# A change to a kernel

A Trainium2 kernel in raw Bass. Each change is traced through the code before it is run; then its result is given, and at the end why.

## The inputs

From the reference program:

~~~python
kernel_name = 'mk_prb_d1_jaxref_r8_c470a9'
~~~

The reference program's inputs, by name, type and shape:

~~~text
L0_attn_x: float32 [16, 512, 128]
L0_attn_Wq: float32 [128, 1024]
L0_attn_Wk: float32 [128, 1024]
L0_attn_Wv: float32 [128, 1024]
L0_attn_Wo: float32 [1024, 128]
L0_attn_bo: float32 [128]
L0_attn_rel_pos_bias: float32 [16, 128]
L0_ffn_wqkv: float32 [2, 128, 1536]
L0_ffn_q_scale: float32 [2, 64]
L0_ffn_k_scale: float32 [2, 64]
L0_ffn_wo: float32 [2, 512, 128]
L0_ffn_ln_g: float32 [2, 128]
L0_ffn_ln_b: float32 [2, 128]
L0_ffn_w1: float32 [2, 128, 682]
L0_ffn_b1: float32 [2, 682]
L0_ffn_w2: float32 [2, 341, 128]
L0_ffn_b2: float32 [2, 128]
~~~

## The kernel

This version passes the check below. Parts that the changes do not touch are left out, as marked.

~~~python
import numpy as np
import concourse.bass as bass
from concourse import mybir
from contextlib import ExitStack
F32 = mybir.dt.float32
F32R = mybir.dt.float32r
ALU = mybir.AluOpType
ACT = mybir.ActivationFunctionType
AX = mybir.AxisListType
P = 128
B, T, D = 16, 512, 128
TT = T // P
NT = B * TT
H, DH = 16, 64
HP = H // 2
HD = H * DH
# ... lines 17 to 19 left out
LN_EPS = 1e-5
FH = 8
FI = FH * DH
FC = FI // P
WIN = 64
HID = 341
CH = [128, 128, 85]
DEPTH = 2
LOFF = [0, 128, 384, 768]
LSZ = 1280
# ... lines 30 to 36 stand in the diff
    return b * per + k
def pair_slots(eng, slot, extra=0):
    for b in range(B):
        for p in range(HP):
            slot(b, p, b % 2)
    for p in range(extra):
        slot(B, p, 0)
def has_scores(b):
    return not isinstance(b, int) or b < B
def has_next(b):
    return not isinstance(b, int) or b < B - 1
def lagging(b, p, par, lag):
    if p >= lag:
        out = (b, p - lag, par)
    elif isinstance(b, int) and b == 0:
        return None
    else:
        out = (b - 1, p - lag + HP, 1 - par)
    return None if isinstance(out[0], int) and out[0] >= B else out
def leading(b, p, par):
    if not has_scores(b) or (p == HP - 1 and not has_next(b)):
# ... lines 58 to 72 stand in the diff
    xf, ident, bank = c["xf"], c["ident"], c["bank"]
    with ExitStack() as ctx:
        def sb(name, shape, dt=F32):
            return ctx.enter_context(nc.sbuf_tensor(name, shape, dt))
        def sem(name):
            return ctx.enter_context(nc.semaphore(name))
        wq_hi, wq_lo = sb("wq_hi", [P, HD], F32R), sb("wq_lo", [P, HD], F32R)
        wk_hi, wk_lo = sb("wk_hi", [P, HD], F32R), sb("wk_lo", [P, HD], F32R)
        wv_hi, wv_lo = sb("wv_hi", [P, HD], F32R), sb("wv_lo", [P, HD], F32R)
        wo = sb("wo_pairs", [P, HP, D])
        bo_b = sb("bo_b", [P, D])
        bias_tab = sb("bias_tab", [P, H, T])
# ... lines 85 to 89 left out
        xb = sb("xb", [P, 2, TT, D])
        yacc = sb("yacc", [P, TT, D])
        xn = sb("xn", [P, TT, D])
        xT_hi, xT_lo = sb("xT_hi", [P, 2, T], F32R), sb("xT_lo", [P, 2, T], F32R)
        q_hi, q_lo = sb("q_hi", [P, 2, T], F32R), sb("q_lo", [P, 2, T], F32R)
        k_hi, k_lo = sb("k_hi", [P, 2, T], F32R), sb("k_lo", [P, 2, T], F32R)
        v = sb("v", [P, TT, HD])
        L = sb("L", [P, RING, 2, LSZ])
        nmax = sb("nmax", [P, RING, 2, TT])
        rsum = sb("rsum", [P, RING, 2, TT])
        rinv = sb("rinv", [P, RING, 2, TT])
        PT = sb("PT", [P, 5, T])
        o = sb("o", [P, 4, T])
        Lf = L[:].rearrange("p r h k -> p (r h k)")
        raw = Lf[:, 0:3 * HD]
# ... lines 105 to 113 stand in the diff
        s_bo = sem("bo_loaded")
        s_rel = sem("rel_loaded")
        s_ext = sem("ext_built")
        s_extd = sem("ext_in_dram")
        s_hank = [sem(f"hankel_loaded{n}") for n in range(4)]
        s_flip = sem("flip_built")
        s_tabp = sem("table_product_done")
        s_tab = sem("bias_tab_near")
        s_far = sem("bias_tab_far")
        s_whi = [sem("wq_hi_out"), sem("wk_hi_out"), sem("wv_hi_out")]
# ... lines 124 to 137 left out
        s_XT, s_XTh, s_XTl = sem("xT_done"), sem("xT_hi_out"), sem("xT_lo_out")
        s_q, s_qh, s_ql = sem("q_done"), sem("q_hi_out"), sem("q_lo_out")
        s_k, s_kh, s_kl = sem("k_done"), sem("k_hi_out"), sem("k_lo_out")
        s_V, s_Ve = sem("v_done"), sem("v_out")
        s_S = [sem("scores_a_done"), sem("scores_b_done")]
        s_L = sem("logits_done")
        s_E = sem("exp_done")
# ... lines 145 to 147 left out
        s_C = {"D": sem("probsT_out_dve"), "A": sem("probsT_out_act")}
        s_PV = [sem("pv_a_done"), sem("pv_b_done")]
        s_O = sem("heads_out")
        s_Y = sem("y_done")
        s_Ya = sem("y_added")
# ... lines 153 to 156 left out
        def copy_fill(eng, copy, engine, tail, k, how=()):
            hb, h, _ = tail
            n = (T, T, T, T, T)[k]
            eng.wait_ge(s_T, at(hb, 5 * HP, 5 * h + k + 1))
            for a in range(2):
                eng.wait_ge(s_PV[a], at(hb, HP, h))
            copy(PT[:, k, 0:n], ps_t[(h + k) % 2][:, 0:n], *how).then_inc(s_C[engine], 1)
        @block.sync
        def _(sp):
            def weight(n, W):
                sp.dma_start(raw[:, n * HD:n * HD + HD], W).then_inc(s_w[n], 16)
            def hankel_rows(n):
                sp.dma_start(hankel[:, 4 * n:4 * n + 4, :],
# ... lines 170 to 181 left out
            sp.dma_start(wo[:], Wo.rearrange("(c p) n -> p c n", p=P)).then_inc(s_wo, 16)
            def turn(b, par):
                if not isinstance(b, int) or b < B - 2:
                    sp.wait_ge(s_Ya, at(b, HP, 2))
                    sp.dma_start(xb[:, par], xv[:, bass.ds(b * TT + 2 * TT, TT), :]).then_inc(s_x[par], 16)
                for half in range(2):
                    sp.wait_ge(s_Ya, at(b, HP, 7 + half))
                    sp.dma_start(ov[:, bass.ds(b * TT + 2 * half, 2), :],
                                 yacc[:, 2 * half:2 * half + 2, :]).then_inc(s_out[half], 16)
            for b in range(B):
                turn(b, b % 2)
            for half in range(2):
                sp.wait_ge(s_out[half], 16 * B)
        @block.gpsimd
        def _(pool):
            nc.gpsimd.memset(ident[:], 0.0).then_inc(s_id0, 1)
            nc.gpsimd.memset(flip, 0.0).then_inc(s_id0, 1)
# ... lines 199 to 202 left out
            nc.gpsimd.affine_select(out=flip, in_=flip, compare_op=ALU.not_equal, fill=1.0, base=1 - P,
# ... lines 204 to 208 left out
            def keep(b, par):
# ... lines 210 to 212 left out
                nc.gpsimd.tensor_tensor(xb[:, par], xb[:, par], bo_b[:].unsqueeze(1).to_broadcast([P, TT, D]),
                                        ALU.add).then_inc(s_xbo, 1)
            def far(n):
                pool.wait_ge(s_tab, n + 1)
                two = bias_tab[:, 2 * n:2 * n + 2, :]
                nc.gpsimd.tensor_copy(two[:, :, 0:T - 2 * P],
                                      two[:, :, T - 2 * P:T - 2 * P + 1].to_broadcast([P, 2, T - 2 * P])).then_inc(s_far, 1)
# ... lines 220 to 228 left out
            def slot(b, p, par):
                if isinstance(b, int) and b == 0 and p < 2:
                    for n in range(3 * p + 2, 3 * p + 5):
                        far(n)
                before = lagging(b, p, par, 1)
                if before is not None:
                    hb, h, _ = before
                    pool.wait_ge(s_R, at(hb, HP, h + 1))
                    pool.sem_inc(s_gate_pool, 1)
                    for a in range(2):
                        for i in range(TT):
                            t = L[:, h % RING, a, LOFF[i]:LOFF[i] + (i + 1) * P]
                            nc.gpsimd.tensor_scalar(t, t, rinv[:, h % RING, a, i:i + 1], 1.0, ALU.mult,
                                                    ALU.mult).then_inc(s_N, 1)
                if p == 2 and has_scores(b) and has_next(b):
                    scale_of(b + 1)
                if p == 4 and has_scores(b) and has_next(b):
                    keep(b + 1, 1 - par)
            pair_slots(pool, slot, 1)
        @block.scalar
        def _(act):
            act.dma_start(ext[:, P:P + NREL], rel).then_inc(s_rel, 16)
            act.dma_start(bo_b[:], bo.partition_broadcast(P)).then_inc(s_bo, 16)
            for n, hi in enumerate((wq_hi, wk_hi)):
                act.wait_ge(s_w[n], 16)
                nc.scalar.activation(hi[:], raw[:, n * HD:n * HD + HD], ACT.Copy).then_inc(s_whi[n], 1)
# ... lines 255 to 261 stand in the diff
                nc.scalar.activation(xT_hi[:, par, :], ps_item[:], ACT.Copy).then_inc(s_XTh, 1)
            def high(lead, s_done, hi, s_high, src=ps_item):
                lb, h, _ = lead
                act.wait_ge(s_done, at(lb, HP, h + 1))
                act.wait_ge(s_S[0], at(lb, 4 * HP, 4 * (h - 1)))
                act.wait_ge(s_S[1], at(lb, 4 * HP, 4 * (h - 1)))
                nc.scalar.activation(hi[:, h % 2, :], src[:], ACT.Copy).then_inc(s_high, 1)
            def value_out(item, src=ps_item):
                vb, n, _ = item
                half, t = divmod(n, TT)
                act.wait_ge(s_V, at(vb, HP, n + 1))
                for a in range(2):
                    act.wait_ge(s_PV[a], at(vb, HP, 4 * half + 4 - HP))
                nc.scalar.activation(v[:, t, half * 512:half * 512 + 512], src[:], ACT.Copy).then_inc(s_Ve, 1)
            xT_high(0, 0)
            high((0, 0, 0), s_q, q_hi, s_qh, ps_q0)
# ... lines 278 to 284 stand in the diff
                lead = leading(b, p, par)
                item = value_item(b, p, par)
# ... lines 287 to 331 stand in the diff
            def gate_dve():
                dve.sem_inc(s_gate_dve, 1)
            def statistics(b, par):
                dve.wait_ge(s_x[par], at(b, 8, 16 - 8 * par) if not isinstance(b, int) else 16 * (b // 2 + 1))
                for t in range(TT):
                    nc.vector.bn_stats(stats[:, t, :], xb[:, par, t, :]).then_inc(s_st, 1)
                dve.wait_ge(s_st, at(b, TT, TT))
                gate_dve()
                for t in range(TT):
                    nc.vector.bn_aggr(mv[:, t, :], stats[:, t, :]).then_inc(s_mv, 1)
# ... lines 342 to 350 left out
            def xT_low(b, par):
                dve.wait_ge(s_XTh, at(b, 1, 1))
                dve.wait_ge(s_S[1], at(b, 4 * HP, -4 * HP))
                nc.vector.tensor_tensor(xT_lo[:, par, :], ps_item[:], xT_hi[:, par, :].bitcast(F32),
                                        ALU.subtract).then_inc(s_XTl, 1)
            def low(lead, s_high, hi, lo, s_low, src=ps_item):
                lb, h, _ = lead
                dve.wait_ge(s_high, at(lb, HP, h + 1))
                nc.vector.tensor_tensor(lo[:, h % 2, :], src[:], hi[:, h % 2, :].bitcast(F32),
                                        ALU.subtract).then_inc(s_low, 1)
# ... lines 361 to 365 left out
            nc.vector.tensor_tensor(wq_lo[:], raw[:, 0:HD], wq_hi[:].bitcast(F32), ALU.subtract).then_inc(s_wlo[0], 1)
            normalise(0, 0)
            dve.wait_ge(s_whi[1], 1)
            nc.vector.tensor_tensor(wk_lo[:], raw[:, HD:2 * HD], wk_hi[:].bitcast(F32), ALU.subtract).then_inc(s_wlo[1], 1)
            xT_low(0, 0)
            low((0, 0, 0), s_qh, q_hi, q_lo, s_ql, ps_q0)
            low((0, 0, 0), s_kh, k_hi, k_lo, s_kl, ps_k0)
            dve.wait_ge(s_wlo[2], 1)
            def slot(b, p, par):
                tail = lagging(b, p, par, LAG)
                lead = leading(b, p, par)
                step = y_step(b, p, par)
# ... lines 378 to 412 stand in the diff
                    dve.wait_ge(s_Y, at(yb, HP, j + 1))
                    if j < 2:
# ... lines 415 to 430 stand in the diff
                    normalise(b + 1, 1 - par)
            pair_slots(dve, slot, 4)
        @block.tensor
        def _(pe):
            def product(out, a, b):
                nc.tensor.matmul(out, a[0], b[0], start=True, stop=False)
                nc.tensor.matmul(out, a[1], b[0], start=False, stop=False)
                return nc.tensor.matmul(out, a[0], b[1], start=False, stop=True)
            def transpose_x(b):
                pe.wait_ge(s_xn, at(b, TT, TT))
                for t in range(TT):
                    last = nc.tensor.transpose(ps_item[:, t * P:t * P + P], xn[:, t, :], ident[:])
                last.then_inc(s_XT, 1)
            def project(lead, hi, lo, s_done, out=ps_item):
                _, h, par = lead
                col = slice(h * P, h * P + P)
# ... lines 447 to 454 stand in the diff
                half, t = divmod(n, TT)
                tok, col = slice(t * P, t * P + P), slice(half * 512, half * 512 + 512)
                product(out[:], (xT_hi[:, par, tok], xT_lo[:, par, tok]),
                        (wv_hi[:, col], wv_lo[:, col])).then_inc(s_V, 1)
            pe.wait_ge(s_id, 1)
            transpose_x(0)
            pe.wait_ge(s_XTl, 1)
            pe.wait_ge(s_wlo[0], 1)
            project((0, 0, 0), wq_hi, wq_lo, s_q, ps_q0)
            pe.wait_ge(s_wlo[1], 1)
            project((0, 0, 0), wk_hi, wk_lo, s_k, ps_k0)
            pe.wait_ge(s_flip, 1)
# ... lines 467 to 473 stand in the diff
                lead = leading(b, p, par)
                item = value_item(b, p, par)
                step = y_step(b, p, par)
                def scores(i):
                    if not has_scores(b):
                        return
# ... lines 480 to 492 stand in the diff
                def transposes(k):
                    if tail is None:
                        return
                    hb, h, _ = tail
                    if k < 2:
                        pe.wait_ge(s_N, at(hb, 8 * HP, 8 * h + 4 * k + 4))
                        free = (hb, h - 1, k + 4)
                    else:
                        free = (hb, h, k - 1)
                    pe.wait_ge(s_C[COPIER[free[2] - 1]], copies(free[0], free[1], COPIER[free[2] - 1], free[2]))
                    if isinstance(hb, int) and (hb, h) == (0, 0) and k == 0:
                        pe.wait_ge(s_tab, H // 2)
                    blocks = ([(0, 0, i) for i in range(4)], [(1, 0, i) for i in range(4)],
                              [(0, 1, 1), (0, 1, 2), (0, 1, 3), (0, 3, 3)], [(1, 1, 1), (1, 1, 2), (1, 1, 3), (1, 3, 3)],
                              [(0, 2, 2), (0, 2, 3), (1, 2, 2), (1, 2, 3)])[k]
                    for n, (a, j, i) in enumerate(blocks):
                        last = nc.tensor.transpose(ps_t[(h + k) % 2][:, n * P:n * P + P],
                                                   L[:, h % RING, a, LOFF[i] + j * P:LOFF[i] + j * P + P], ident[:])
                    last.then_inc(s_T, 1)
                def heads_out():
                    if tail is None:
                        return
# ... lines 515 to 521 stand in the diff
                            pe.wait_ge(s_C[COPIER[f]], copies(hb, h, COPIER[f], f + 1))
                        for a in range(2):
                            fill, off = places[a]
                            head = (2 * h + a) * DH
                            last = nc.tensor.matmul(ps_o[DH * a:DH * a + DH, j * P:T], v[:, j, head:head + DH],
                                                    PT[:, fill, off:off + T - j * P], start=(j == 0), stop=(step_ == 3))
                            if step_ == 3:
                                last.then_inc(s_PV[a], 1)
                def y_share():
                    if step is None:
                        return
                    yb, j, _ = step
# ... lines 534 to 587 stand in the diff
        for t in range(TT):
            slot(b, t)
    for n in range(lag):
        slot(B + n // TT, n % TT)
def tile_back(b, t, lag):
    up, ht = divmod(t - lag, TT)
    hb = b + up if up else b
    if isinstance(hb, int) and not 0 <= hb < B:
        return None
    return hb, ht
def batch_slots(eng, slot, lag):
    for b in range(B + lag):
        slot(b, b % 2)
def batch_back(b, lag):
    if isinstance(b, int) and not 0 <= b - lag < B:
        return None
    return b - lag
def load_shifted(sp, hs, xf, b, t, s_hs):
    x_t = xf[:, bass.ds(b * TT + t, 1), :].squeeze(1)
    half = D // 2
    sp.dma_start(hs[:, t, 0:half], x_t[:, 0:half]).then_inc(s_hs, 16)
    sp.dma_start(hs[1:P, t, half:D], x_t[0:P - 1, half:D]).then_inc(s_hs, 16)
    if t > 0:
        x_p = xf[:, bass.ds(b * TT + t - 1, 1), :].squeeze(1)
        sp.dma_start(hs[0:1, t, half:D], x_p[P - 1:P, half:D]).then_inc(s_hs, 16)
def load_shifted_batch(sp, hs, xf, b, r, s_hs):
    x_b = xf[:, bass.ds(b * TT, TT), :]
    half = D // 2
    sp.dma_start(hs[:, r, :, 0:half], x_b[:, :, 0:half]).then_inc(s_hs, 16)
    sp.dma_start(hs[1:P, r, :, half:D], x_b[0:P - 1, :, half:D]).then_inc(s_hs, 16)
    sp.dma_start(hs[0:1, r, 1:TT, half:D], x_b[P - 1:P, 0:TT - 1, half:D]).then_inc(s_hs, 16)
def shifted_count(t):
    return 48 if t > 0 else 32
def load_attention_weights(eng, c, d, l, s):
    def row(a):
        return a[bass.ds(l, 1), :].to_broadcast([P, DH])
    eng.dma_start(c["wqkv"][:], d["wqkv"][bass.ds(l, 1), :, :].squeeze(0)).then_inc(s, 16)
    eng.dma_start(c["wo4"][:], d["wo"][bass.ds(l, 1), :, :].squeeze(0).rearrange("(c p) n -> p c n", p=P)).then_inc(s, 16)
    eng.dma_start(c["qk_scale"][:, 0, :], row(d["q_scale"])).then_inc(s, 16)
    eng.dma_start(c["qk_scale"][:, 1, :], row(d["k_scale"])).then_inc(s, 16)
def local_attention(nc, c, d, l, w):
    xf, ident, bank, hs, sem = c["xf"], c["ident"], c["bank"], c["hs"], w["attn"]
    ps_q, ps_k, ps_v, ps_s, ps_t, ps_o = bank[0], bank[1], bank[2], bank[3:5], bank[5:7], bank[7]
# ... lines 631 to 633 left out
    L, rmax, nmax, rsum, rinv, PT, OT = (w[n] for n in ("L", "rmax", "nmax", "rsum", "rinv", "PT", "OT"))
# ... lines 635 to 638 left out
    def _(sp):
# ... lines 640 to 652 left out
        def slot(b, t):
            if not isinstance(b, int) or 0 < b < B:
# ... lines 655 to 671 left out
    def _(pool):
# ... lines 673 to 680 left out
        def slot(b, t):
# ... lines 682 to 694 left out
            if three is not None:
                tb, tt = three
                pool.wait_ge(sem["rinv_even"], at(tb, TT, tt + 1))
                a = L[:, tt % 2, 0]
# ... lines 699 to 710 left out
    def _(act):
        def slot(b, t):
# ... lines 713 to 720 left out
            def exps(a, tile):
                if tile is None:
                    return
                ob, ot = tile
                act.wait_ge(sem["nmax"], at(ob, TT, ot + 1))
                act.wait_ge(sem["PT_done"], at(ob, 2 * TT, 2 * (ot - 1)))
                for k in range(FC):
                    nc.scalar.activation(L[:, ot % 2, a, k, :], ps_s[a][:, k * P:k * P + P], ACT.Exp,
                                         bias=nmax[:, ot % 2, a, k:k + 1], scale=rn[:, ot % 2, 2 * k + a:2 * k + a + 1],
                                         accum_out=rsum[:, ot % 2, a, k:k + 1]).then_inc(sem[("exp_even", "exp_odd")[a]], 1)
            def rotated_out(k):
# ... lines 732 to 738 left out
                nc.scalar.activation(dst, ps_t[k][:].rearrange("p (c q) -> p c q", c=FC), ACT.Copy).then_inc(
                    sem[("qT_out", "kT_out")[k]], 1)
            def probs_out(a):
# ... lines 742 to 747 left out
                nc.scalar.activation(PT[:, a].rearrange("p k q -> p (k q)"), ps_t[a][:], ACT.Copy).then_inc(sem[f"PT_out{a}"], 1)
            if now is not None:
                act.wait_ge(sem["hT_done"], at(b, TT, t + 1))
                act.wait_ge(sem["v_done"], at(b, TT, t - 1))
                nc.scalar.activation(hT_hi[:, t % 2, :], ps_q[:, 0:P], ACT.Copy).then_inc(sem["hT_hi"], 1)
            exps(1, three)
# ... lines 754 to 756 left out
            if four is not None:
# ... lines 758 to 761 left out
                nc.scalar.activation(OT[:], ps_o[:].rearrange("p (c q) -> p c q", c=FC), ACT.Copy).then_inc(sem["OT_out"], 1)
            if one is not None:
# ... lines 764 to 767 left out
                nc.scalar.activation(v[:, vt, :], ps_v[:], ACT.Copy).then_inc(sem["v_out"], 1)
# ... lines 769 to 771 left out
            exps(0, two)
        tile_slots(act, slot)
    @block.vector
    def _(dve):
# ... lines 776 to 779 left out
        def slot(b, t):
            now, one, two, three, four, five = (tile_back(b, t, k) for k in range(6))
            def inverse(a, tile):
# ... lines 783 to 786 left out
                nc.vector.reciprocal(rinv[:, tt % 2, a, :], rsum[:, tt % 2, a, :]).then_inc(sem[("rinv_even", "rinv_odd")[a]], 1)
            def table_product(k, n):
# ... lines 789 to 791 left out
                src, name = (ps_q, ps_k)[k], ("q_products", "k_products")[k]
# ... lines 793 to 795 left out
                ins = nc.vector.tensor_tensor(ab[:, it % 2, k, n, :].rearrange("p (h e) -> p h e", h=FH),
                                              src[:].rearrange("p (h e) -> p h e", h=FH),
# ... lines 798 to 809 left out
            def maxima(a):
# ... lines 811 to 814 left out
                if a == 0:
                    dve.wait_ge(sem["nmax"], at(ob, TT, ot))
                nc.vector.tensor_reduce(rmax[:, a, :], ps_s[a][:].rearrange("p (k j) -> p k j", k=FC), AX.X,
# ... lines 818 to 825 left out
            if four is not None:
                tb, tt = four
                dve.wait_ge(sem["rinv_odd"], at(tb, TT, tt + 1))
                a = L[:, tt % 2, 1]
# ... lines 830 to 834 left out
            if three is not None:
# ... lines 836 to 840 left out
                nc.vector.scalar_tensor_tensor(out=nmax[:, ot % 2], in0=rmax[:], scalar=-1.0,
                                               in1=rn[:, ot % 2, 0:FH].rearrange("p (k a) -> p a k", a=2),
                                               op0=ALU.mult, op1=ALU.mult).then_inc(sem["nmax"], 1)
            table_product(0, 1)
            if five is not None:
# ... lines 846 to 848 left out
                nc.vector.tensor_tensor(a, ps_o[:, 0:D], a, ALU.add).then_inc(sem["x_out"], 1)
# ... lines 850 to 866 left out
    def _(pe):
        pe.wait_ge(sem["w_lo"], 1)
        def slot(b, t):
            now, one, two, three, four, five = (tile_back(b, t, k) for k in range(6))
            def project(k, ps, tile):
                ib, it = tile
                col = slice(k * FI, k * FI + FI)
                nc.tensor.matmul(ps[:], hT_hi[:, it % 2, :], w_hi[:, col], start=True, stop=False)
                nc.tensor.matmul(ps[:], hT_lo[:, it % 2, :], w_hi[:, col], start=False, stop=False)
                return nc.tensor.matmul(ps[:], hT_hi[:, it % 2, :], w_lo[:, col], start=False, stop=True)
            def rotated_T(k, tile):
# ... lines 878 to 885 left out
                for n in range(FC):
                    last = nc.tensor.transpose(ps_t[k][:, n * P:n * P + P], qkr[:, ot % 2, k, n * P:n * P + P], ident[:])
                last.then_inc(sem[("qT_done", "kT_done")[k]], 1)
            def scores():
                if three is None:
                    return
                ob, ot = three
                for a in range(2):
                    pe.wait_ge(sem[("exp_even", "exp_odd")[a]], at(ob, FC * TT, FC * ot))
                    nc.tensor.matmul(ps_s[a][:].rearrange("p (k j) -> p k j", k=FC), ident_r[:],
                                     mask[:, min(ot, 1), :].unsqueeze(1).to_broadcast([P, FC, P]), start=True, stop=False,
                                     skip_group_check=True)
                pe.wait_ge(sem["qT_out"], at(ob, TT, ot + 1))
                pe.wait_ge(sem["kT_out"], at(ob, TT, ot + 1))
                pe.sem_inc(w["gate_pe"], 1)
                for k in range(FC):
                    for half in range(2):
                        for a in range(2):
                            r, q, o = slice(DH * a, DH * a + DH), slice(WIN * half, WIN * half + WIN), ot * P + WIN * half
                            last = nc.tensor.matmul(ps_s[a][q, k * P:k * P + P], qT[r, k, q], kT[r, k, o:o + P],
                                                    start=False, stop=(k == FC - 1), skip_group_check=True)
                            if k == FC - 1 and half == 1:
                                last.then_inc(sem[("scores_even", "scores_odd")[a]], 1)
            def probs_T(a):
# ... lines 910 to 915 left out
                for k in range(FC):
                    last = nc.tensor.transpose(ps_t[a][:, k * P:k * P + P], L[:, tt % 2, a, k, :], ident[:])
                last.then_inc(sem["PT_done"], 1)
            def values():
# ... lines 920 to 929 left out
                for k in range(FC):
                    for half in range(2):
                        for a in range(2):
                            head, q = slice((2 * k + a) * DH, (2 * k + a) * DH + DH), slice(WIN * half, WIN * half + WIN)
                            o = k * P + WIN * half
                            last = nc.tensor.matmul(ps_o[DH * a:DH * a + DH, o:o + WIN], (vm, v)[half][:, tt, head],
                                                    PT[:, a, k, q], start=True, stop=True)
                            if k == FC - 1 and half == 1:
                                last.then_inc(sem[("pv_even", "pv_odd")[a]], 1)
            if one is not None:
                ib, it = one
                pe.wait_ge(sem["hT_lo"], at(ib, TT, it + 1))
                project(0, ps_q, one).then_inc(sem["q_done"], 1)
            rotated_T(1, three)
            if one is not None:
                pe.wait_ge(sem["k_squared"], at(ib, TT, it))
                pe.wait_ge(sem["k_products"], at(ib, TT, it))
                project(1, ps_k, one).then_inc(sem["k_done"], 1)
            scores()
            probs_T(0)
            probs_T(1)
            if five is not None:
                xb, xt = five
                pe.wait_ge(sem["OT_out"], at(xb, TT, xt + 1))
                for k in range(FC):
                    last = nc.tensor.matmul(ps_o[:, 0:D], OT[:, k, :], c["wo4"][:, k, :], start=(k == 0), stop=(k == FC - 1))
                last.then_inc(sem["wo_done"], 1)
            if one is not None:
                pe.wait_ge(sem["v_out"], at(ib, TT, it))
                project(2, ps_v, one).then_inc(sem["v_done"], 1)
# ... lines 960 to 969 left out
def gated_mlp(nc, c, d, l, w):
    xf, ident, bank, sem = c["xf"], c["ident"], c["bank"], w["mlp"]
    ps_g, ps_a, ps_t, ps_y = bank[0:3], bank[3:6], bank[6], bank[7]
# ... lines 973 to 978 left out
    def _(sp):
        load_attention_weights(sp, c, d, 1 - l, sem["weights"])
        def slot(b, r):
            if isinstance(b, int) and (b < 2 or b >= B):
# ... lines 983 to 1011 left out
    def _(act):
        def slot(b, r):
            one, two = batch_back(b, 1), batch_back(b, 2)
            def gelu(j):
# ... lines 1016 to 1020 left out
                nc.scalar.activation(G[0:n, j, :], ps_g[j][0:n, :], ACT.Gelu, bias=c["b1"][0:n, 3 + j:4 + j]).then_inc(sem["gelu"], 1)
            gelu(0)
            if one is not None:
                act.wait_ge(sem["T_done"], at(one, 1, 1))
                act.wait_ge(sem["hT_lo"], at(one, 1, 0))
                nc.scalar.activation(hT[:], ps_t[:], ACT.Identity, scale=c["ln"][:, 0:1], bias=c["ln"][:, 1:2]).then_inc(sem["hT_out"], 1)
                act.wait_ge(sem["ga_done"], at(one, 6, -6))
                nc.scalar.activation(hT_hi[:, 1 - r, :], ps_t[:], ACT.Identity, scale=c["ln"][:, 0:1],
                                     bias=c["ln"][:, 1:2]).then_inc(sem["hT_hi"], 1)
# ... lines 1030 to 1033 left out
    def _(dve):
        def gate():
            dve.sem_inc(w["gate_dve"], 1)
        def slot(b, r):
# ... lines 1038 to 1055 left out
            if now is not None:
                dve.wait_ge(sem[f"hs{r}"], at(b, 24, 48 - 24 * r) if not isinstance(b, int) else 48 * (b // 2 + 1))
# ... lines 1058 to 1066 left out
            if three is not None:
                dve.wait_ge(sem["y_done"], at(three, 1, 1))
                a = xf[:, bass.ds(three * TT, TT), :]
                nc.vector.tensor_tensor(a, ps_y[:].rearrange("p (t d) -> p t d", d=D), a, ALU.add).then_inc(sem["x_out"], 1)
# ... lines 1071 to 1074 left out
    def _(pe):
        def slot(b, r):
# ... lines 1077 to 1086 left out
            def second(tiles):
                for t in tiles:
                    for j in range(3):
                        n = CH[j] + (1 if j == 2 else 0)
                        last = nc.tensor.matmul(ps_y[:, t * D:t * D + D], Hh[0:n, 1 - r, j, t * P:t * P + P], c["w2"][0:n, j, :],
                                                start=(j == 0), stop=(j == 2))
                return last
# ... lines 1094 to 1102 left out
            if one is not None:
                pe.wait_ge(sem["hn"], at(one, TT, TT))
                pe.wait_ge(sem["hT_hi"], at(one, 1, 0))
                for t in range(TT):
                    last = nc.tensor.transpose(ps_t[:, t * P:t * P + P], hn[:, t, :], ident[:])
                last.then_inc(sem["T_done"], 1)
# ... lines 1109 to 1116 left out
ATTN_SEMS = ["hs0", "hs1", "hs2", "hs3", "weights", "tab", "w_hi", "w_lo", "hT_done", "hT_hi", "hT_lo", "q_done", "k_done", "v_done",
             "v_out", "q_squared", "k_squared", "ssum", "ssq", "rn", "q_products", "k_products", "q_rotated", "k_rotated", "kr", "qT_done", "qT_out", "kT_done",
             "kT_out", "scores_even", "scores_odd", "rmax", "nmax", "exp_even", "exp_odd", "rinv_even", "rinv_odd", "probs_even", "probs_odd",
# ... lines 1120 to 1122 left out
def transformer(nc, c, d):
    with ExitStack() as ctx:
# ... lines 1125 to 1128 left out
        c["hs"] = sb("hs", [P, TT, D])
        c["wqkv"] = sb("wqkv", [P, 3 * FI])
        c["wo4"] = sb("wo4", [P, FC, D])
        c["qk_scale"] = sb("qk_scale", [P, 2, DH])
        c["w1"] = sb("w1", [P, 2 * HID])
        c["w2"] = sb("w2", [P, 3, D])
        c["b1"] = sb("b1", [P, 6])
        c["ln"] = sb("ln", [P, 2])
        acc = sb("acc", [P, NT, D])
# ... lines 1138 to 1143 left out
        sb("qT", [P, FC, P]), sb("kT", [P, FC, WIN + T]), sb("v", [P, TT, FI]), sb("vm", [P, TT, FI])
        sb("L", [P, 2, 2, FC, P]), sb("rmax", [P, 2, FC])
        for n in ("nmax", "rsum", "rinv"):
# ... lines 1147 to 1149 left out
        sb("hn", [P, TT, D]), sb("mT", [P, T]), sb("Hh", [P, 2, 3, T])
        w["mT_hi"], w["mT_lo"] = (w[n][:, 0:2 * T].rearrange("p (r t) -> p r t", r=2) for n in ("w_hi", "w_lo"))
        w["G"] = w["ab"][:].rearrange("p r x n f -> p (r x n) f")[:, 0:3, :]
        sb("hs2", [P, 2, TT, D])
        sb("w1_hi", [P, 2 * HID], F32R), sb("w1_lo", [P, 2 * HID], F32R)
        w["attn"] = {n: ctx.enter_context(nc.semaphore("attn_" + n)) for n in ATTN_SEMS}
        w["mlp"] = {n: ctx.enter_context(nc.semaphore("mlp_" + n)) for n in MLP_SEMS}
# ... lines 1157 to 1224 left out
def rope_constants():
    f = np.float32
    half = np.arange(0, DH, 2, dtype=f)
    inv_freq = f(1.0) / np.power(f(10000.0), half / f(DH))
    t = np.arange(T, dtype=f)
    ang = t[:, None] * inv_freq[None, :].astype(f)
    base = (half + f(0.4 * DH)) / f(1.4 * DH)
    power = (t - T // 2) / f(WIN // 2)
    scale = np.power(base[None, :], power[:, None])
    cos, sin = np.cos(ang), np.sin(ang)
    both = lambda a, b: np.concatenate([a, b], axis=1).astype(f)
    s8 = scale * f(8.0)
    return np.stack([both(cos * s8, cos * s8), both(sin * s8, -sin * s8),
                     both(cos / scale, cos / scale), both(sin / scale, -sin / scale)], axis=1)
def program(nc, x, Wq, Wk, Wv, Wo, bo, rel, wqkv, q_scale, k_scale, wo, ln_g, ln_b, w1, b1, w2, b2, rope, out, ext_dram):
    with ExitStack() as ctx:
        c = {"xf": ctx.enter_context(nc.sbuf_tensor("xf", [P, NT, D], F32)),
             "ident": ctx.enter_context(nc.sbuf_tensor("ident", [P, P], F32)),
             "bank": [ctx.enter_context(nc.psum_tensor(f"bank{i}", [P, 512], F32)) for i in range(8)]}
        d = {"wqkv": wqkv, "q_scale": q_scale, "k_scale": k_scale, "wo": wo, "ln_g": ln_g, "ln_b": ln_b,
# ... lines 1245 to 1269 left out
~~~

## The check

Each version is built for the chip and then run in the instruction-level simulator with its race detector on. The run must end, and the outputs must be finite and agree with the reference within bounds. A version can fail by a data race, a semaphore race, a deadlock, NaN or inf, wrong values, a read of memory that it has not written, or a refusal by the build. The simulator fills memory that was never written with NaN and refuses most reads of bytes that still belong to an earlier tile.

## Change 1, to the kernel above

~~~diff
--- before.py
+++ after.py
@@ -30,7 +30,8 @@
 POFF = [0, 512, 896, 1152]
 RING = 4
 LAG = 2
-COPIER = "DADAD"
+COPIER = "DADAA"
+TAKEN = ((1, 0), (1, 1), (0, 1), (2, 1), (2, 0), (3, 0), (0, 0), (3, 1))
 def at(b, per, k):
     if isinstance(b, int):
         return max(per * b + k, 0)
@@ -58,15 +59,17 @@
         return None
     return (b, p + 1, par) if p < HP - 1 else (b + 1, 0, 1 - par)
 def value_item(b, p, par):
-    if p >= 5:
-        return (b + 1, p - 5, 1 - par) if has_scores(b) and has_next(b) else None
-    return (b, p + 3, par) if has_scores(b) else None
+    if p >= 6:
+        return (b + 1, p - 6, 1 - par) if has_scores(b) and has_next(b) else None
+    return (b, p + 2, par) if has_scores(b) else None
 def y_step(b, p, par):
     if p >= 4:
         return (b, p - 4, par) if has_scores(b) else None
     if isinstance(b, int) and b == 0:
         return None
     return (b - 1, p + 4, 1 - par)
+def taken(b, p, i, a):
+    return at(b, 8 * HP, 8 * p + TAKEN.index((i, a)) + 1)
 def copies(b, p, engine, upto):
     return at(b, HP * COPIER.count(engine), COPIER.count(engine) * p + COPIER[:upto].count(engine))
 def causal_attention(nc, c, x, Wq, Wk, Wv, Wo, bo, rel, out, ext_dram):
@@ -105,9 +108,9 @@
         hankel = Lf[:, 6144:6144 + H * 2 * P].rearrange("p (h c) -> p h c", h=H)
         ext = PT[0:H, 0, 0:EXT]
         flip = o[:, 0, 0:P]
-        ps_s = (bank[0:2], bank[2:4])
         ps_t, ps_o, ps_item = bank[4:6], bank[6], bank[7]
-        ps_q0, ps_k0, ps_v0, ps_flip = bank[0], bank[1], (bank[2], bank[3], bank[7]), bank[4:7]
+        ps_s = [(bank[2 * a][:, 0:P], (ps_o, ps_item)[a][:, 0:2 * P], bank[2 * a][:, P:T], bank[2 * a + 1][:]) for a in range(2)]
+        ps_q0, ps_k0, ps_v0, ps_flip = bank[0], bank[1], bank[2:4], bank[4:6]
         s_x = [sem("x_loaded_even"), sem("x_loaded_odd")]
         s_w = [sem("wq_loaded"), sem("wk_loaded"), sem("wv_loaded")]
         s_wo = sem("wo_loaded")
@@ -255,7 +258,7 @@
             def table_out(n):
                 act.wait_ge(s_tabp, n + 1)
                 nc.scalar.activation(bias_tab[:, 2 * n:2 * n + 2, T - 2 * P:T],
-                                     ps_flip[n % 3][:].rearrange("p (h c) -> p h c", h=2), ACT.Copy).then_inc(s_tab, 1)
+                                     ps_flip[n % 2][:].rearrange("p (h c) -> p h c", h=2), ACT.Copy).then_inc(s_tab, 1)
             def xT_high(b, par):
                 act.wait_ge(s_XT, at(b, 1, 1))
                 act.wait_ge(s_S[1], at(b, 4 * HP, -4 * HP))
@@ -278,7 +281,7 @@
             high((0, 0, 0), s_k, k_hi, s_kh, ps_k0)
             for n in range(2):
                 table_out(n)
-            for n in range(3):
+            for n in range(2):
                 value_out((0, n, 0), ps_v0[n])
             def slot(b, p, par):
                 tail = lagging(b, p, par, LAG)
@@ -287,45 +290,45 @@
                 def fills(k):
                     if tail is not None:
                         copy_fill(act, nc.scalar.activation, "A", tail, k, (ACT.Copy,))
-                def exps(i, a):
-                    if not has_scores(b):
+                def exps(i, a, pair=(b, p)):
+                    if pair is None or not has_scores(pair[0]):
                         return
-                    act.wait_ge(s_L, at(b, 8 * HP, 8 * p + 2 * i + a + 1))
-                    t = L[:, p % RING, a, LOFF[i]:LOFF[i] + (i + 1) * P]
-                    nc.scalar.activation(t, t, ACT.Exp, bias=nmax[:, p % RING, a, i:i + 1], scale=-1.0,
-                                         accum_out=rsum[:, p % RING, a, i:i + 1]).then_inc(s_E, 1)
-                first = isinstance(b, int) and b == 0 and p < 2
+                    eb, ep = pair[:2]
+                    act.wait_ge(s_L, taken(eb, ep, i, a))
+                    t = L[:, ep % RING, a, LOFF[i]:LOFF[i] + (i + 1) * P]
+                    nc.scalar.activation(t, t, ACT.Exp, bias=nmax[:, ep % RING, a, i:i + 1], scale=-1.0,
+                                         accum_out=rsum[:, ep % RING, a, i:i + 1]).then_inc(s_E, 1)
+                first = b == 0 and p < 2
+                exps(3, 1, lagging(b, p, par, 1))
                 if first:
                     table_out(3 * p + 2)
+                exps(1, 1)
+                if lead is not None:
+                    high(lead, s_q, q_hi, s_qh, ps_o)
                 fills(1)
-                exps(0, 0)
-                if lead is not None:
-                    high(lead, s_q, q_hi, s_qh)
+                exps(2, 1)
+                if item is not None:
+                    value_out(item)
                 exps(0, 1)
-                exps(1, 0)
                 if first:
                     table_out(3 * p + 3)
                     table_out(3 * p + 4)
                 fills(3)
-                exps(1, 1)
+                if p == 4 and has_scores(b) and has_next(b):
+                    xT_high(b + 1, 1 - par)
                 exps(2, 0)
-                if COPIER[4] == "A":
-                    fills(4)
+                fills(4)
+                exps(0, 0)
                 if lead is not None:
                     high(lead, s_k, k_hi, s_kh)
-                exps(2, 1)
                 exps(3, 0)
-                exps(3, 1)
+                exps(1, 0)
                 if tail is not None:
                     hb, h, _ = tail
                     for a in range(2):
                         act.wait_ge(s_PV[a], at(hb, HP, h + 1))
                     act.wait_ge(s_Y, at(b, HP, p - 4))
                     nc.scalar.activation(o[:, h % 4, :], ps_o[:], ACT.Copy).then_inc(s_O, 1)
-                if item is not None:
-                    value_out(item)
-                if p == 4 and has_scores(b) and has_next(b):
-                    xT_high(b + 1, 1 - par)
             pair_slots(act, slot, 4)
         @block.vector
         def _(dve):
@@ -378,35 +381,35 @@
                 def logits(i, a):
                     if not has_scores(b):
                         return
-                    dve.wait_ge(s_S[a], at(b, 4 * HP, 4 * p + i + 1))
-                    if i == 0:
+                    dve.wait_ge(s_S[a], at(b, 4 * HP, 4 * p + (2, 3, 2, 4)[i]))
+                    if (i, a) == TAKEN[0]:
                         dve.wait_ge(s_T, at(b, 5 * HP, 5 * (p - RING + 1)))
-                        if isinstance(b, int) and b == 0:
+                        if b == 0:
                             dve.wait_ge(s_far, p + 1)
                     gate_dve()
                     nc.vector.tensor_tensor_reduce(
-                        out=L[:, p % RING, a, LOFF[i]:LOFF[i] + (i + 1) * P], in0=ps_s[a][i % 2][:, 0:(i + 1) * P],
+                        out=L[:, p % RING, a, LOFF[i]:LOFF[i] + (i + 1) * P], in0=ps_s[a][i],
                         in1=bias_tab[:, 2 * p + a, T - (i + 1) * P:T], scale=-1.0 / DH, scalar=3.0e38,
                         op0=ALU.add, op1=ALU.min, accum_out=nmax[:, p % RING, a, i:i + 1]).then_inc(s_L, 1)
                 def fills(k):
                     if tail is not None:
                         copy_fill(dve, nc.vector.tensor_copy, "D", tail, k)
+                logits(1, 0)
                 before = lagging(b, p, par, 1)
                 if before is not None:
                     hb, h, _ = before
                     dve.wait_ge(s_E, at(hb, 8 * HP, 8 * h + 8))
                     nc.vector.reciprocal(rinv[:, h % RING].rearrange("p a i -> p (a i)"),
                                          rsum[:, h % RING].rearrange("p a i -> p (a i)")).then_inc(s_R, 1)
-                logits(0, 0)
+                logits(1, 1)
+                fills(0)
                 logits(0, 1)
-                fills(0)
-                logits(1, 0)
-                logits(1, 1)
+                logits(2, 1)
+                if lead is not None:
+                    low(lead, s_qh, q_hi, q_lo, s_ql, ps_o)
                 fills(2)
-                if lead is not None:
-                    low(lead, s_qh, q_hi, q_lo, s_ql)
                 logits(2, 0)
-                logits(2, 1)
+                logits(3, 0)
                 if step is not None:
                     yb, j, ypar = step
                     half = slice(2 * (j % 2), 2 * (j % 2) + 2)
@@ -415,16 +418,14 @@
                         dve.wait_ge(s_xbo, at(yb, 1, 1))
                         dve.wait_ge(s_out[j % 2], at(yb, 16, 0))
                     src = xb[:, ypar, half, :] if j < 2 else yacc[:, half, :]
-                    nc.vector.tensor_tensor(yacc[:, half, :], ps_item[:, 0:2 * D].rearrange("p (t d) -> p t d", d=D), src,
+                    nc.vector.tensor_tensor(yacc[:, half, :], ps_o[:, 0:2 * D].rearrange("p (t d) -> p t d", d=D), src,
                                             ALU.add).then_inc(s_Ya, 1)
-                logits(3, 0)
-                if COPIER[4] == "D":
-                    fills(4)
+                if p == 4 and has_scores(b) and has_next(b):
+                    xT_low(b + 1, 1 - par)
+                logits(0, 0)
                 if lead is not None:
                     low(lead, s_kh, k_hi, k_lo, s_kl)
                 logits(3, 1)
-                if p == 4 and has_scores(b) and has_next(b):
-                    xT_low(b + 1, 1 - par)
                 if p == 2 and has_scores(b) and has_next(b):
                     statistics(b + 1, 1 - par)
                 if p == 3 and has_scores(b) and has_next(b):
@@ -447,8 +448,8 @@
                 product(out[:], (hi[:, col], lo[:, col]), (xT_hi[:, par, :], xT_lo[:, par, :])).then_inc(s_done, 1)
             def flip_rows(n):
                 pe.wait_ge(s_hank[n // 2], 16)
-                pe.wait_ge(s_tab, max(n - 2, 0))
-                nc.tensor.matmul(ps_flip[n % 3][:], flip, hankel[:, 2 * n:2 * n + 2, :].rearrange("p h c -> p (h c)"),
+                pe.wait_ge(s_tab, max(n - 1, 0))
+                nc.tensor.matmul(ps_flip[n % 2][:], flip, hankel[:, 2 * n:2 * n + 2, :].rearrange("p h c -> p (h c)"),
                                  start=True, stop=True).then_inc(s_tabp, 1)
             def values_of(item, out=ps_item):
                 _, n, par = item
@@ -467,7 +468,7 @@
             for n in range(2):
                 flip_rows(n)
             pe.wait_ge(s_wlo[2], 1)
-            for n in range(3):
+            for n in range(2):
                 values_of((0, n, 0), ps_v0[n])
             def slot(b, p, par):
                 tail = lagging(b, p, par, LAG)
@@ -480,13 +481,17 @@
                     if i == 0:
                         pe.wait_ge(s_ql, at(b, HP, p + 1))
                         pe.wait_ge(s_kl, at(b, HP, p + 1))
-                    pe.wait_ge(s_L, at(b, 8 * HP, 8 * p + 2 * i - 2))
+                        pe.wait_ge(s_L, at(b, 8 * HP, 8 * p - 1))
+                    elif i == 1:
+                        pe.wait_ge(s_O, at(b, HP, p - 2))
+                    elif i == 3:
+                        pe.wait_ge(s_L, at(b, 8 * HP, 8 * p))
                     r, tok, keys = p % 2, slice(i * P, i * P + P), slice(0, (i + 1) * P)
                     last = [None, None]
                     for n, (kk, qq) in enumerate(((k_hi, q_hi), (k_lo, q_hi), (k_hi, q_lo))):
                         for a in range(2):
                             row = slice(DH * a, DH * a + DH)
-                            last[a] = nc.tensor.matmul(ps_s[a][i % 2][:, keys], qq[row, r, tok], kk[row, r, keys],
+                            last[a] = nc.tensor.matmul(ps_s[a][i], qq[row, r, tok], kk[row, r, keys],
                                                        start=(n == 0), stop=(n == 2))
                     for a in range(2):
                         last[a].then_inc(s_S[a], 1)
@@ -515,7 +520,10 @@
                     hb, h, _ = tail
                     if h % 4 == 0:
                         pe.wait_ge(s_Ve, at(hb, HP, 4 if h == 0 else 8))
-                    pe.wait_ge(s_O, at(hb, HP, h))
+                    if step is not None:
+                        pe.wait_ge(s_Ya, at(step[0], HP, step[1] + 1))
+                    else:
+                        pe.wait_ge(s_ql, at(b, HP, p + 2))
                     for step_, (j, places) in enumerate(((0, ((0, 0), (1, 0))), (1, ((2, 0), (3, 0))),
                                                          (3, ((2, 384), (3, 384))), (2, ((4, 0), (4, 256))))):
                         for f in {0: (0, 1), 1: (2, 3), 3: (), 2: (4,)}[j]:
@@ -534,54 +542,53 @@
                     g = j // 2
                     if isinstance(yb, int) and (yb, j) == (0, 0):
                         pe.wait_ge(s_wo, 16)
-                    pe.wait_ge(s_O, at(yb, HP, 2 * g + 2))
+                    pe.wait_ge(s_O, at(b, HP, p - 2))
+                    if lead is not None:
+                        pe.wait_ge(s_ql, at(b, HP, p + 2))
+                    elif has_scores(b):
+                        pe.wait_ge(s_L, taken(b, p, 1, 0))
                     for u in range(2):
                         t = 2 * (j % 2) + u
                         for w in range(2):
                             pr = 2 * g + w
-                            last = nc.tensor.matmul(ps_item[:, u * D:u * D + D], o[:, pr % 4, t * P:t * P + P], wo[:, pr, :],
+                            last = nc.tensor.matmul(ps_o[:, u * D:u * D + D], o[:, pr % 4, t * P:t * P + P], wo[:, pr, :],
                                                     start=(w == 0), stop=(w == 1))
                     last.then_inc(s_Y, 1)
-                first = isinstance(b, int) and b == 0 and p < 2
-                if isinstance(b, int) and (b, p) == (0, 0):
-                    pe.wait_ge(s_Ve, 3)
+                if (b, p) == (0, 0):
+                    pe.wait_ge(s_Ve, 2)
                 scores(0)
+                scores(2)
                 scores(1)
-                if first:
+                scores(3)
+                if b == 0 and p < 2:
                     for n in range(3 * p + 2, 3 * p + 5):
                         flip_rows(n)
                 transposes(0)
+                if lead is not None:
+                    pe.wait_ge(s_L, taken(b, p, 1, 0))
+                    project(lead, wq_hi, wq_lo, s_q, ps_o)
                 transposes(1)
-                if lead is not None:
-                    if not has_next(b) and p > 5:
-                        pe.wait_ge(s_Ya, at(b, HP, p - 4))
-                    else:
-                        pe.wait_ge(s_Ve, at(b, HP, p + 3))
-                    if p == 5:
-                        pe.wait_ge(s_XTl, at(b, 1, 2) if has_next(b) else at(b, 1, 1))
-                    project(lead, wq_hi, wq_lo, s_q)
                 transposes(2)
+                if item is not None:
+                    pe.wait_ge(s_L, taken(b, p, 1, 1))
+                    if p == 6:
+                        pe.wait_ge(s_XTl, at(b, 1, 2))
+                    values_of(item)
                 transposes(3)
-                scores(2)
-                scores(3)
-                if lead is not None:
-                    pe.wait_ge(s_ql, at(b, HP, p + 2))
-                elif step is not None:
-                    pe.wait_ge(s_Ya, at(b, HP, p - 4))
+                if p == 4 and has_scores(b) and has_next(b):
+                    pe.wait_ge(s_Ve, at(b, HP, p + 3))
+                    transpose_x(b + 1)
                 y_share()
                 transposes(4)
                 if lead is not None:
-                    if step is not None:
-                        pe.wait_ge(s_Ya, at(b, HP, p - 3))
+                    if p == 4 and has_next(b):
+                        pe.wait_ge(s_XTl, at(b, 1, 2))
+                    elif item is not None:
+                        pe.wait_ge(s_Ve, at(b, HP, p + 3))
+                    else:
+                        pe.wait_ge(s_L, taken(b, p, 1, 1))
                     project(lead, wk_hi, wk_lo, s_k)
                 heads_out()
-                if item is not None:
-                    if lead is not None:
-                        pe.wait_ge(s_kl, at(b, HP, p + 2))
-                    values_of(item)
-                if p == 4 and has_scores(b) and has_next(b):
-                    pe.wait_ge(s_Ve, at(b, HP, p + 4))
-                    transpose_x(b + 1)
             pair_slots(pe, slot, 4)
 def tile_slots(eng, slot, lag=TT + 1):
     for b in range(B):
~~~

### Trace

1. The diff, hunk by hunk.
- `COPIER` becomes "DADAA" (D two fills, A three) and `TAKEN` is new. `value_item` shifts from p+3 to p+2, and `taken` is new.
- `ps_s[a]` becomes four views: i=0 and i=2 share bank 2a, i=1 lies in `ps_o` or `ps_item` columns 0:256, and i=3 is bank 2a+1. `ps_flip` is banks 4 and 5, `ps_v0` banks 2 and 3.
- `table_out` and the initial `value_out` loop shrink to match.
- The ACT slot is reordered, with exp (3,1) deferred one slot. q is now read from `ps_o`.
- DVE logits are reordered. `low` for q and the y addition read `ps_o`.
- `flip_rows` waits `s_tab` n-1, and two values are projected up front.
- PE scores run 0, 2, 1, 3 with new waits. `heads_out`, `y_share` and the slot body get new waits and a new order.

2. Do the logits wait for the right score count? Scores issue as 0, 2, 1, 3, so `s_S[a]` reaches 4p+1, +2, +3, +4 in that order. `(2, 3, 2, 4)[i]` makes logits 0 and 2 wait for 4p+2, logits 1 for 4p+3 and logits 3 for 4p+4. Logit 0 therefore starts only after score 2, the other writer of its bank, is done. The second `start=True` in that bank clears bits of a closed group, not data, as the Trainium skill's PSUM page states. No bank conflict arises here.

3. Are the score banks free? The DVE order is (1,0), (1,1), (0,1), (2,1), (2,0), (3,0), (0,0), (3,1), the order of `TAKEN`. `scores(0)` waits `s_L` 8p-1, which includes the previous slot's (0,0), so banks 0 and 2 are empty. `scores(3)` waits 8p, covering (3,1). `scores(1)` needs `ps_o` and `ps_item`. For `ps_o`, `s_O` at p-2 means slot p-1's pair p-3 has been copied out. For `ps_item`, the last user is the k projection, and `s_kl` p+1 covers its ACT and DVE reads.

4. `ps_o` inside one slot has these writers:
- scores(1), then the q projection after `taken(b, p, 1, 0)`;
- `y_share` after `s_ql` p+2, which follows the ACT copy through `s_qh`;
- `heads_out` after `s_Ya` step+1, or `s_ql` when there is no step (b=0, p=2 or 3).

With b=15, p=7 there is no lead, and `y_share` waits `taken` instead. Every handover in these slots has a wait.

5. `ps_item` inside one slot: `values_of` waits `taken(b, p, 1, 1)`. At p=4 `transpose_x` waits `s_Ve` p+3=7. Item p+2 is the (p+3)rd value, so the number agrees; at p=6 item (b+1,0) is value 8b+9, again p+3. The k projection waits `s_XTl`, `s_Ve` or `taken`. At p=6 the `s_XTl` wait at b+2 covers the next batch's xT, made in slot 4.

6. Are `v` and the fills ordered? Item (b+1,0) at slot 6 waits PV 8b+4, given in slot 5. Item (b+1,4) at slot 2 waits 8b+8, given in slot 1. ACT issues fills 1, 3, 4 and DVE fills 0, 2, which match `copies`. `transposes(0)` waits for fill 3 of the previous pair, which is in the same `ps_t` bank. That ordering holds.

7. Start-up: flips use banks 4 and 5. `flip_rows(4)` waits `s_tab` 3, given by `table_out(2)`, which ACT issues before it waits for q. `flip_rows(7)` waits 6, given by `table_out(5)` at the head of ACT's slot 1. The first transposes wait `s_tab` 8. Banks 2 and 3 are released by `s_Ve` 2, and banks 0 and 1 by `s_ql`, `s_kl`.

8. Is there a cycle in a middle slot? DVE's reciprocal needs `s_E` 8h+8, given by ACT's first exp of the slot, which needs only the previous slot's logit. PE's `transposes(0)` needs `s_N` of the pair before that. `low` for k needs ACT's `high`, which follows exp (0,0), and DVE issues logits(0,0) before that `low`. No cycle appears.

9. The last slots and the new `y_share` wait. `pair_slots(pe, slot, 4)` also runs b=B=16 with p=0..3. `y_step(16, p)` gives (15, p+4), so `y_share` runs in all four. Its line is `pe.wait_ge(s_O, at(b, HP, p - 2))`, using the slot's own b and p where the old line used `at(yb, HP, 2 * g + 2)`. Values:
- p=0: 128-2 = 126;
- p=1: 127;
- p=2: 128;
- p=3: 129.

How many increments does `s_O` get? ACT issues one per slot whose `tail` is not None. `lagging(16, 0, 0, 2)` is (15,6) and `lagging(16, 1, 0, 2)` is (15,7). `lagging(16, 2, 0, 2)` would be (16,0), and `out[0] >= B` returns None; p=3 likewise. The total is 16 × 8 = 128. The printed code has no other increment of `s_O`.

10. Does the last trip escape the wait? In slot (16,3) step is (15,7), so there is no early return, and `at` clamps only from below. PE waits for 129 for ever. The last `s_Y` is never given, DVE stays at `dve.wait_ge(s_Y, at(yb, HP, j + 1))` for j=7, and `s_Ya` stops one short. SP's `turn(15, ...)` then waits at `at(b, HP, 7 + half)` with half=1. The old line asked for 8 of batch 15, that is 128, which is reached.

11. The same expression in `scores(1)` runs only with `has_scores(b)`, so its largest value is 120+5 = 125 and it is harmless.

12. Weighing: no unordered access was found in the printed slots, and the new operands are PSUM reads on ACT and DVE and PE writes within one bank, which are legal. The wait for 129 against 128 increments is certain on every schedule and falls in the last slot of the attention block. The forecast is a hang of PE there, with DVE and SP behind it. The left-out lines could only matter if one also incremented `s_O`.

Verdict before the run: it deadlocks (chance of passing: 4 in 100).

### Result

The version deadlocked.

~~~text
DeadlockException: Deadlock detected!
simulate(): machine quiescent with 22 timeline(s) still parked — deadlock:
  The program has branches, so an instruction said to be still to come may never run.
  Core 0: PE is stuck at I-24399 (Matmult, kernel.py:554): heads_out (Sem159) is 128 and must be >= 129. Everything found on this core that adds to it has run; ACT I-7271 (Activation, kernel.py:331) is the last in program order.
  Core 0: PL is stuck at I-24417 (EventSemaphore, just before kernel.py:1193): barrier_Pool_Activation_PE_DVE_SP_gather (Sem96) is 1 and must be >= 4. SP I-24414 (Drain, just before kernel.py:1176) would add 1, but comes 3 instructions after I-156, where SP is stuck; 18 more instructions would add to it.
  Core 0: ACT is stuck at I-24409 (EventSemaphore, just after kernel.py:331): barrier_Pool_Activation_PE_DVE_SP_release (Sem97) is 0 and must be >= 1. PL I-24418 (EventSemaphore, just before kernel.py:1193) would add 4, but comes 1 instruction after I-
~~~

## Trying a fix

Steps 9 and 10 found it: PE, stuck at I-24399, needs heads_out >= 129, which is `s_O` in slot (16,3), and it stands at 128. The count needs a cap. `y_share` there also lacks a `s_Ya` wait for slot (16,2)'s reading of `ps_o`, since `heads_out` returns early.

~~~diff
--- before.py
+++ after.py
@@ -543,9 +543,11 @@
                     if isinstance(yb, int) and (yb, j) == (0, 0):
                         pe.wait_ge(s_wo, 16)
-                    pe.wait_ge(s_O, at(b, HP, p - 2))
+                    pe.wait_ge(s_O, at(yb, HP, min(j + 2, HP)))
                     if lead is not None:
                         pe.wait_ge(s_ql, at(b, HP, p + 2))
                     elif has_scores(b):
                         pe.wait_ge(s_L, taken(b, p, 1, 0))
+                    else:
+                        pe.wait_ge(s_Ya, at(yb, HP, j))
                     for u in range(2):
                         t = 2 * (j % 2) + u
~~~

The counts stay 126, 127 and 128 in the first three drain slots; the last becomes 128, which ACT supplies. In earlier batches only j=7 asks for one less, and `scores(1)` has already waited for it. The new `s_Ya` values, 124 to 127, come from earlier slots, so they add no cycle and order the last overwrite of `ps_o`. The main risk is a race in the reordered slots that the hang hid. Chance of passing: 85 in 100.

The patched version passed the check.

The run confirms that the capped wait is reachable and that every engine finishes; the patched version was not run on a chip. The patch cures the fault and keeps the new bank plan. Of the added `s_Ya` waits, those in slots (16,0) to (16,2) repeat what `heads_out` has already waited for, so only slot (16,3) gains order. The printed code shows no other place to mend.

## Why change 1 failed

The deciding rule comes from the code and the message: no semaphore wait may exceed its total increments. A chip would hang too; the Trainium skill's debugging page names unsatisfiable semaphore waits as a cause of hangs. Before the change, the removed line `pe.wait_ge(s_Ya, at(b, HP, p - 4))` also made PE wait in the drain slots for the previous y addition.

The trace in hindsight. The forecast was right, by the right cause: steps 9 and 10 decided it. The result settles the doubt over left-out lines in step 12: the message finds no further instruction that adds to `s_O`. What the trace missed is the handover of `ps_o` from slot (16,2) to slot (16,3). Step 4 covered slots with a lead, start-up slots and b=15, p=7, and did not try the two drain slots without a tail, where `heads_out` supplies no `s_Ya` wait. The patched version has that wait. No run had the capped count without it, so a race there is read from the code alone.

To carry over. When a wait count is rewritten from the consumer's item index to the loop's slot index, evaluate it in every drain slot and compare it with the total number of increments. In those slots, also check which waits vanish with an early return.
